# A change to a kernel

A Trainium2 kernel in raw Bass. Each change is traced through the code before it is run; then its result is given, and at the end why.

## The inputs

From the reference program:

~~~python
kernel_name = 'mk_vit_tower_d1_tok_img768_r4_859951'
~~~

The reference program's inputs, by name, type and shape:

~~~text
x: float32 [16, 3, 112, 112]
L0_tok_conv_w: float32 [192, 3, 16, 16]
L0_tok_conv_b: float32 [192]
L0_tok_pos_table: float32 [1024, 192]
L0_attn_W_Q: float32 [12, 192, 64]
L0_attn_b_Q: float32 [12, 64]
L0_attn_W_K: float32 [12, 192, 64]
L0_attn_b_K: float32 [12, 64]
L0_attn_W_V: float32 [12, 192, 64]
L0_attn_b_V: float32 [12, 64]
L0_attn_W_O: float32 [12, 64, 192]
L0_attn_b_O: float32 [192]
L0_ffn_gate_w: float32 [8, 192]
L0_ffn_w13: float32 [8, 1024, 192]
L0_ffn_w2: float32 [8, 192, 512]
L0_ffn_norm_w: float32 [8, 192]
~~~

## The kernel

This version passes the check below. Parts that the changes do not touch are left out, as marked.

~~~python
from contextlib import ExitStack
import numpy as np
import concourse.bass as bass
from concourse import mybir
IMAGES, CHANNELS, SIDE, PATCH = 16, 3, 112, 16
PER_SIDE = SIDE // PATCH
TOK = PER_SIDE * PER_SIDE
D = 192
DA, DR = 128, 64
HEADS, DH = 12, 64
QKV = HEADS * DH
HP = HEADS // 2
EXPERTS, TOPK, HID = 8, 2, 512
N = IMAGES * TOK
CAP = -(-5 * TOPK * N // (4 * EXPERTS))
GRID = 32
PT = 2 * TOK
PAIRS = IMAGES // 2
PH = 4
SLOT = 64
EVEN = TOK + 1
KC = CHANNELS * PATCH * PATCH // 128
STRIDE = 256
EROWS = (CAP + 1) // 2
EC = 2 * EROWS
JT = HID // 128
XW = D + 4
FAR = float(1 << 20)
LN_EPS, RMS_EPS = 1e-5, 1e-6
IGNORE = -100000.0
def vit_block(nc, patches, conv_w, w_qkv, w_o, w13, w2, by_column, by_row, before, blank, out):
    f32, f32r, bf16, u32 = mybir.dt.float32, mybir.dt.float32r, mybir.dt.bfloat16, mybir.dt.uint32
    ALU, ACT, AX = mybir.AluOpType, mybir.ActivationFunctionType, mybir.AxisListType
    slots = nc.dram_tensor("slots", [EXPERTS * STRIDE, XW], f32, kind="Internal").ap()
    with ExitStack() as ctx:
        def sb(name, shape, dt=f32):
            return ctx.enter_context(nc.sbuf_tensor(name, shape, dt))
        def sem(name):
            return ctx.enter_context(nc.semaphore(name))
# ... lines 40 to 45 left out
        bq, bk, bv = (columns[:, 128 + w * HP:128 + (w + 1) * HP] for w in range(3))
        gatew = columns[0:D // 2, 128 + 3 * HP:128 + 3 * HP + 2 * EXPERTS].rearrange("q (c e) -> q c e", c=2)
        mask = columns[:, 128 + 3 * HP + 2 * EXPERTS:]
        rowwise = sb("rowwise", [PT, 3 * D + TOPK * EXPERTS + PAIRS])
        posb, convb, bo = (rowwise[:, w * D:(w + 1) * D] for w in range(3))
        eno = rowwise[:, 3 * D:3 * D + TOPK * EXPERTS].rearrange("q (k e) -> q k e", k=TOPK)
        tno = rowwise[:, 3 * D + TOPK * EXPERTS:]
        earlier = sb("earlier", [PT, PT], bf16)
        ones = sb("ones", [PT, PT], bf16)
        mhalf = sb("mhalf", [PT, 1])
# ... lines 56 to 61 left out
        qT = sb("qT", [128, HP, PH, 2, SLOT])
        kB = sb("kB", [128, HP, PH, 2, 2, TOK])
# ... lines 64 to 87 left out
        row = sb("row", [PT, 2, TOPK, XW])
# ... lines 89 to 104 left out
        base = sb("base", [PT, 2, D])
        W13 = 2 * HID
        RAW = 2 * W13 + 2
        raw13 = [raw[:, j * RAW:(j + 1) * RAW] for j in range(2)]
        wo = raw[:, 0:HP * D].rearrange("q (c d) -> q c d", c=HP)
        wsp = wqkv[:].rearrange("q w s c n -> q (w s c n)")[:, 0:8 * W13].rearrange("q (j s c n) -> q j s c n", j=2, s=2, c=2)
        meta = sb("meta", [EROWS, EXPERTS, 2, 2])
        cwe = sb("cwe", [EROWS, 2, 2])
        toke = sb("toke", [EROWS, 2, 2], u32)
        zeA = sb("zeA", [128, 2, 2, EC], f32r)
        zeR = sb("zeR", [128, 2, EC], f32r)
        xflat = xp[:].rearrange("p a c t -> p (a c t)")
        w2s = xflat[:, 0:2 * JT * D].rearrange("p (j t d) -> p j t d", j=2, t=JT)
        xe = xflat[:, 2 * JT * D:2 * JT * D + 4 * XW].rearrange("p (j r d) -> p j r d", j=2, r=2)
        vflat = v[:].rearrange("p a n -> p (a n)")
        hT = vflat[:, 0:2 * JT * EC].rearrange("p (j t n) -> p j t n", j=2, t=JT)
        sg = vflat[:, 2 * JT * EC:2 * JT * EC + 4 * EC].rearrange("p (k n) -> p k n", k=4)
        ye = qT[:].rearrange("p a b c d -> p (a b c d)")[:, 0:4 * D].rearrange("p (j r d) -> p j r d", j=2, r=2)
        ps = ctx.enter_context(nc.psum_tensor("ps", [128, 8, 512], f32))
        ld_columns, ld_rowwise, ld_before, ld_wo, zeroed = (sem(x) for x in ("ld_columns", "ld_rowwise", "ld_before", "ld_wo", "zeroed"))
        ld_conv = [sem(f"ld_conv{j}") for j in range(2)]
        ld_x = [sem(f"ld_x{p}") for p in range(PH)]
        ld_qkv = [sem(f"ld_qkv{w}") for w in range(3)]
        ld_w = [sem(f"ld_w{j}") for j in range(2)]
        ld_d = [sem(f"ld_d{j}") for j in range(2)]
        ld_e = [sem(f"ld_e{j}") for j in range(2)]
# ... lines 131 to 140 left out
        y2T_ready, ssq_ready, rrms_ready, row_ready = (sem(x) for x in ("y2T_ready", "ssq_ready", "rrms_ready", "row_ready"))
# ... lines 142 to 145 left out
        based = [sem(f"based{a}") for a in range(2)]
        dve_seq, pool_seq = sem("dve_seq"), sem("pool_seq")
        et_done, gu_done, down_done = sem("et_done"), sem("gu_done"), sem("down_done")
        zehi_ready, zelo_ready, sg_ready, hT_ready = (sem(x) for x in ("zehi_ready", "zelo_ready", "sg_ready", "hT_ready"))
        ehi_ready, elo_ready, meta_ready, toke_ready, ye_ready = (sem(x) for x in ("ehi_ready", "elo_ready", "meta_ready", "toke_ready", "ye_ready"))
        added = [[sem(f"added{j}{r}") for r in range(2)] for j in range(2)]
        flushed = sem("flushed")
        held = sem("held")
        BIAS = 2
        counted = (et_done, gu_done, down_done, zehi_ready, zelo_ready, sg_ready, hT_ready, ehi_ready, elo_ready,
                   meta_ready, toke_ready, ye_ready, flushed)
        def at(per_expert, m, c, more=0):
            return 2 * per_expert * m + (BIAS + per_expert * c + more)
        CA = KC // 2
        FIRST, LAST = range(PH), range(PH, PAIRS)
        block = ctx.enter_context(nc.Block())
        def conv_bank(p):
            return PH + p if p < PH else 6
        def yt_bank(p):
            return p if p < PH else 7 if p < PAIRS - 2 else p % 2
        STEPS = range(-2, PAIRS + 2)
        def in_pairs(p):
            return 0 <= p < PAIRS
        def embedded(s):
            return (s + PH + 2,) if -2 <= s < 2 else ()
        @block.sync
        def _(sp):
            def load_w13(e, j):
                sp.dma_start(raw13[j], w13[e]).then_inc(ld_w[j], 16)
            def load_w2(e, j):
                sp.dma_start(w2s[:, j], w2[e]).then_inc(ld_d[j], 16)
            def load_slots(e, j):
                sp.dma_start(xe[:, j], slots[bass.ds(e * STRIDE, STRIDE), :].rearrange("(p two) d -> p two d", two=2)).then_inc(ld_e[j], 16)
            sp.dma_start(convw[:, 0:CA], conv_w[:, 0:CA]).then_inc(ld_conv[0], 16)
            sp.dma_start(xp[:, 0], patches[0]).then_inc(ld_x[0], 16)
            sp.dma_start(convw[:, CA:KC], conv_w[:, CA:KC]).then_inc(ld_conv[1], 16)
            for p in FIRST[1:]:
                sp.dma_start(xp[:, p], patches[p]).then_inc(ld_x[p], 16)
            for w in range(3):
                sp.dma_start(raw[:, w * 2 * QKV:(w + 1) * 2 * QKV], w_qkv[w]).then_inc(ld_qkv[w], 16)
            for c in counted:
                sp.sem_inc(c, BIAS)
            for p in FIRST:
                sp.wait_ge(conv_done, p + 1)
                sp.dma_start(xp[:, p], patches[PH + p]).then_inc(ld_x[p], 16)
            sp.wait_ge(wlo_ready, 1)
            sp.dma_start(wo, w_o).then_inc(ld_wo, 16)
            for e in range(EXPERTS):
                sp.dma_start(slots[e * STRIDE:(e + 1) * STRIDE, :], blank).then_inc(zeroed, 16)
            sp.dma_start(out[N:N + STRIDE, :], blank[:, 0:D]).then_inc(zeroed, 16)
            sp.wait_ge(wlo_ready, 3)
            sp.wait_ge(wo_ready, 1)
            sp.wait_ge(bo_done, 1)
            for j in range(2):
                load_w13(j, j)
            sp.wait_ge(conv_done, PAIRS)
            for j in range(2):
                load_w2(j, j)
            for p in range(PAIRS):
                sp.wait_ge(base_ready, p + 1)
                sp.dma_start(out[p * PT:(p + 1) * PT, :], base[:, p % 2, :]).then_inc(based[p % 2], 16)
            for a in range(2):
                for k in range(TOPK):
                    sp.wait_ge(scattered[a][k], 16 * PAIRS // 2)
            load_slots(0, 0)
            load_slots(1, 1)
            def reload(m, c, j):
                sp.wait_ge(elo_ready, at(1, m, c + 1))
                sp.wait_ge(zelo_ready, at(1, m, c + 1))
                load_w13(2 * m + c + 2, j)
                sp.wait_ge(et_done, at(1, m, c + 1))
                sp.wait_ge(meta_ready, at(1, m, c + 1))
                load_slots(2 * m + c + 2, j)
            def reload_w2(m, c, j):
                sp.wait_ge(down_done, at(2, m, c + 1))
                load_w2(2 * m + c + 2, j)
            reload(0, 0, 0)
            reload(0, 1, 1)
            with sp.Fori(0, EXPERTS // 2 - 2) as m:
                for j in range(2):
                    reload(m, 2 + j, j)
                    reload_w2(m, j, j)
            for j in range(2):
                reload_w2(EXPERTS // 2 - 2, j, j)
        @block.tensor
        def _(pe):
            mm = nc.tensor.matmul
# ... lines 233 to 286 left out
                    def tokens(t):
                        return t.rearrange("p a (i s) -> p (a i) s", i=2)[:, :, 0:EVEN]
# ... lines 289 to 361 left out
            def keep_busy(n, bank):
                for _ in range(n):
                    mm(ps[:, bank, :], filler[:, 0:128], filler[:], start=True, stop=True)
# ... lines 365 to 411 left out
            def transpose_x(e, j):
                for r in range(2):
                    c = r * EROWS
                    nc.tensor.transpose(ps[:, j, c:c + EROWS], xe[0:EROWS, j, r, 0:DA], ident[0:EROWS, 0:EROWS])
                    last = nc.tensor.transpose(ps[0:DR, j, EC + c:EC + c + EROWS], xe[0:EROWS, j, r, DA:D], ident[0:EROWS, 0:EROWS])
                last.then_inc(et_done, 1)
            def gate_up(m, c, j):
                pe.wait_ge(zehi_ready, at(1, m, c + 1))
                pe.wait_ge(elo_ready, at(1, m, c + 1))
                for jt in range(JT):
                    if c:
                        pe.wait_ge(hT_ready, at(JT, m, c, jt - 3))
                    for u in range(2):
                        o = ps[:, 2 + jt, u * EC:(u + 1) * EC]
                        w = slice(u * HID + 128 * jt, u * HID + 128 * (jt + 1))
                        mm(o, wsp[:, j, 0, 0, w], zeA[:, j, 0, :], start=True, stop=False)
                        mm(o, wsp[:, j, 1, 0, w], zeA[:, j, 0, :], start=False, stop=False)
                        if jt == 0 and u == 0:
                            pe.wait_ge(zelo_ready, at(1, m, c + 1))
                        mm(o, wsp[:, j, 0, 0, w], zeA[:, j, 1, :], start=False, stop=False)
                        mm(o, wsp[:, j, 0, 1, w], zeR[:, j, :], start=False, stop=False)
                        last = mm(o, wsp[:, j, 1, 1, w], zeR[:, j, :], start=False, stop=True)
                    last.then_inc(gu_done, 1)
            def down(m, c, j):
                pe.wait_ge(hT_ready, at(JT, m, c + 1))
                pe.wait_ge(ld_d[j], 16 * (m + 1))
                for r in range(2):
                    pe.wait_ge(ye_ready, at(2, m, c - 1, r + 1))
                    for jt in range(JT):
                        last = mm(ps[0:EROWS, 6 + r, 0:D], hT[:, j, jt, r * EROWS:(r + 1) * EROWS], w2s[:, j, jt, :],
                                  start=(jt == 0), stop=(jt == JT - 1))
                    last.then_inc(down_done, 1)
            for j in range(2):
                pe.wait_ge(ld_e[j], 16)
                transpose_x(j, j)
            keep_busy(4, 2)
            gate_up(0, 0, 0)
            with pe.Fori(0, EXPERTS // 2 - 1) as m:
                for j in range(2):
                    gate_up(m, 1 + j, 1 - j)
                    pe.wait_ge(ld_e[j], 16 * (m + 2))
                    pe.wait_ge(zelo_ready, at(1, m, 1 + j))
                    transpose_x(2 * m + 2 + j, j)
                    down(m, j, j)
            gate_up(EXPERTS // 2 - 1, 1, 1)
            for j in range(2):
                down(EXPERTS // 2 - 1, j, j)
        @block.scalar
        def _(act):
            A = nc.scalar.activation
            act.dma_start(columns[:], by_column).then_inc(ld_columns, 16)
            act.dma_start(rowwise[:], by_row).then_inc(ld_rowwise, 16)
            act.dma_start(earlier[:], before).then_inc(ld_before, 16)
            def y_hi(p):
                act.wait_ge(yt_done, p + 1)
                q, bank = p % PH, yt_bank(p)
                A(yA[:, 0, q, :].rearrange("q (i s) -> q i s", i=2)[:, :, 0:TOK], ps[:, bank, 0:PT].rearrange("q (i t) -> q i t", i=2), ACT.Copy)
                A(yR[0:DR, q, :].rearrange("q (i s) -> q i s", i=2)[:, :, 0:TOK], ps[0:DR, bank, 128:128 + PT].rearrange("q (i t) -> q i t", i=2),
                  ACT.Copy).then_inc(yhi_ready, 1)
            def queries_keys(half, some):
                for n in some:
                    w, hp = n // HP, n % HP
# ... lines 474 to 481 left out
            def split_qkv(w):
                act.wait_ge(ld_qkv[w], 16)
                A(wqkv[:, w, 0].rearrange("q c n -> q (c n)"), raw[:, 2 * QKV * w:2 * QKV * (w + 1)], ACT.Copy).then_inc(whi_ready, 1)
# ... lines 485 to 499 left out
            def exponentials(p):
                act.wait_ge(sx_ready, p + 1)
                if p >= 2:
                    act.wait_ge(pt_done, p - 1)
                A(prob[:, p % 2, :, 0:TOK], sm[:, p % 2], ACT.Exp).then_inc(exp_ready, 1)
            def values(p):
                act.wait_ge(v_done, p + 1)
                A(v[:, p % PH, :].rearrange("r (j n) -> r j n", j=2), ps[:, 2:4, 0:384], ACT.Copy).then_inc(v_ready, 1)
# ... lines 508 to 517 left out
            def rows(p):
                act.wait_ge(rrms_ready, p + 1)
                if p == 0:
                    act.wait_ge(ld_rowwise, 16)
                if p >= 2:
                    for k in range(TOPK):
                        act.wait_ge(scattered[p % 2][k], 16 * (p // 2))
                A(row[:, p % 2, :, 0:D], y2[:, p % PH, None, :].to_broadcast([PT, TOPK, D]), ACT.Copy, scale=rrms[:, p % 2:p % 2 + 1])
                A(row[:, p % 2, :, D + 1:D + 2], tno[:, p:p + 1, None].to_broadcast([PT, TOPK, 1]), ACT.Copy).then_inc(row_ready, 1)
            def transposed_y2(p):
                act.wait_ge(y2t_done, p + 1)
                if p >= 1:
                    act.wait_ge(lg_done, p)
                A(y2T[:], ps[0:D // 2, 7, 0:2 * PT].rearrange("q (c t) -> q c t", c=2), ACT.Copy).then_inc(y2T_ready, 1)
            split_qkv(0)
            act.wait_ge(y_zeroed, 1)
# ... lines 534 to 545 left out
            for s in STEPS:
# ... lines 547 to 568 left out
                if s == PH - 2:
                    queries_keys(1, range(2 * HP))
                    exponentials(s + 2)
            def split_hi(j, c):
                A(wsp[:, j, 0, c, :], raw13[j][:, c * W13:(c + 1) * W13], ACT.Copy).then_inc(ehi_ready, 1)
            def x_hi(m, c, j):
                act.wait_ge(et_done, at(1, m, c + 1))
                A(zeA[:, j, 0, :], ps[:, j, 0:EC], ACT.Copy, scale=raw13[j][:, 2 * W13:2 * W13 + 1])
                A(zeR[0:DR, j, :], ps[0:DR, j, EC:2 * EC], ACT.Copy, scale=raw13[j][0:DR, 2 * W13 + 1:2 * W13 + 2]).then_inc(zehi_ready, 1)
            def silu(m, c, jt):
                act.wait_ge(gu_done, at(JT, m, c, jt + 1))
                if c:
                    act.wait_ge(hT_ready, at(JT, m, c, jt - 3))
                A(sg[:, jt, :], ps[:, 2 + jt, 0:EC], ACT.Silu).then_inc(sg_ready, 1)
            def weigh(m, c, j):
                act.wait_ge(toke_ready, at(1, m, c + 1))
                act.wait_ge(flushed, at(1, m, c - 1))
                for r in range(2):
                    act.wait_ge(down_done, at(2, m, c, r + 1))
                    A(ye[0:EROWS, j, r, :], ps[0:EROWS, 6 + r, 0:D], ACT.Copy, scale=cwe[:, j, r:r + 1]).then_inc(ye_ready, 1)
            for j in range(2):
                act.wait_ge(ld_w[j], 16)
                for c in range(2):
                    split_hi(j, c)
            for j in range(2):
                x_hi(0, j, j)
            for jt in range(JT):
                silu(0, 0, jt)
            with act.Fori(0, EXPERTS // 2 - 1) as m:
                for j in range(2):
                    for jt in range(JT):
                        silu(m, 1 + j, jt)
                        if jt == 0:
                            act.wait_ge(ld_w[j], 16 * (m + 2))
                        if jt < 2:
                            split_hi(j, jt)
                    x_hi(m, 2 + j, j)
                    weigh(m, j, j)
            for jt in range(JT):
                silu(EXPERTS // 2 - 1, 1, jt)
            for j in range(2):
                weigh(EXPERTS // 2 - 1, j, j)
        @block.gpsimd
        def _(pool):
            P = nc.gpsimd
# ... lines 614 to 630 left out
            def norm(p):
                a = slice(p % 2, p % 2 + 1)
                pool.wait_ge(mv_ready, p + 1)
                power(rstd[:, a], ve[:, a], mv[:, p % 2, 1:2], 1.0, LN_EPS).then_inc(rstd_ready, 1)
            def biased(p):
                pool.wait_ge(y_ready, p + 1)
                pool.wait_ge(bo_ready, 1)
                P.tensor_tensor(h[:, p, :], h[:, p, :], bo[:], ALU.add).then_inc(hb_ready, 1)
            def shift(p):
                pool.wait_ge(smax_ready, p + 1)
                P.tensor_tensor(sm[:, p % 2], sm[:, p % 2], smax[:, p % 2, :, None].to_broadcast([128, HEADS, TOK]), ALU.subtract).then_inc(sx_ready, 1)
            def scatter(p):
                pool.wait_ge(row_ready, p + 1)
                pool.wait_ge(slot_ready, p + 1)
                if p == 0:
                    pool.wait_ge(zeroed, 16 * (EXPERTS + 1))
                for k in range(TOPK):
                    P.indirect_dma_start(slots, bass.IndirectOffsetOnAxis(slot[:, p % PH, k:k + 1], 0), row[:, p % 2, k, :], None,
                                         bounds_check=EXPERTS * STRIDE - 1, oob_is_err=False).then_inc(scattered[p % 2][k], 16)
            for p in FIRST:
                norm(p)
            for s in STEPS:
# ... lines 653 to 658 left out
                if in_pairs(s - 1):
                    a = slice((s - 1) % 2, (s - 1) % 2 + 1)
                    pool.wait_ge(mv2_ready, s)
                    power(rstd2[:, a], ve2[:, a], mv2[:, (s - 1) % 2, 1:2], 1.0, LN_EPS).then_inc(rstd2_ready, 1)
                    pool.wait_ge(ssq_ready, s)
                    power(rrms[:, a], msq[:, a], ssq[:, a], 1.0 / D, RMS_EPS / 4).then_inc(rrms_ready, 1)
                if in_pairs(s - 2):
                    pool.wait_ge(before_done, s - 1)
                    P.tensor_tensor(seen[:], seen[:], both[:, s % 2, :], ALU.add).then_inc(seen_ready, 1)
                    scatter(s - 2)
                if s == PH - 2:
                    shift(s + 2)
            for a in range(2):
                pool.wait_ge(based[a], 16 * PAIRS // 2)
            pool.wait_ge(zeroed, 16 * (EXPERTS + 1))
            with pool.Fori(0, EXPERTS // 2) as m:
                for j in range(2):
                    for r in range(2):
                        pool.wait_ge(ye_ready, at(2, m, j, r + 1))
                        pool.sem_inc(held, 1)
                        P.indirect_dma_start(out, bass.IndirectOffsetOnAxis(toke[:, j, r:r + 1], 0), ye[0:EROWS, j, r, :], None,
                                             bounds_check=N + STRIDE - 1, oob_is_err=True, compute_op=ALU.add).then_inc(added[j][r], 16)
                    for r in range(2):
                        pool.wait_ge(added[j][r], 16 * (m + 1))
                    pool.sem_inc(flushed, 1)
        @block.vector
        def _(dve):
            V = nc.vector
            n = 0
            def mark(ins):
                nonlocal n
                n += 1
                ins.then_inc(dve_seq, 1)
                return n
            def then(ins):
                dve.wait_ge(dve_seq, mark(ins))
            def embed(p):
# ... lines 696 to 708 left out
                def two(t):
                    return t.rearrange("q (i s) -> q i s", i=2)
# ... lines 711 to 713 left out
            def keys(half, some):
                for hp in some:
                    m = HP + hp
                    dve.wait_ge(qk_done, 2 * HP * half + m + 1)
                    o = ps[DH:128, (0, 1, 4, 5)[m % 4], 0:2 * PH * EVEN].rearrange("q (s t) -> q s t", t=EVEN)
                    V.tensor_scalar(kB[DH:128, hp].rearrange("q p i a t -> q (p i) a t")[:, :, 1, :], o[:, :, 0:TOK], bk[DH:128, hp:hp + 1], None,
                                    ALU.add).then_inc(k1_ready, 1)
            def soften(p):
                a = p % 2
                dve.wait_ge(s_done, p + 1)
                if p >= 2:
                    dve.wait_ge(exp_ready, p - 1)
                for b in range(2):
                    last = V.scalar_tensor_tensor(sm[:, a, 6 * b:6 * b + 6, :], ps[:, b, 0:3 * PT].rearrange("q (h t) -> q h t", t=TOK), DH ** -0.5,
                                                  mask[:, None, :].to_broadcast([128, 6, TOK]), ALU.mult, ALU.add)
                last.then_inc(sm_ready, 1)
                dve.wait_ge(sm_ready, p + 1)
                V.reduce_max(smax[:, a, :], sm[:, a], AX.X).then_inc(smax_ready, 1)
# ... lines 732 to 737 left out
            def outputs_lo(p):
                dve.wait_ge(zhi_ready, p + 1)
                V.tensor_tensor(zs[:, p % 2, 1].rearrange("q (b h) t -> q b (h t)", b=2), ps[:, 4:6, 0:3 * PT],
                                zs[:, p % 2, 0].rearrange("q (b h) t -> q b (h t)", b=2).bitcast(f32), ALU.subtract).then_inc(z_ready, 1)
            def norm2(p):
                dve.wait_ge(rstd2_ready, p + 1)
                V.tensor_scalar(y2[:, p % PH, :], h2[:, p % PH, :], mv2[:, p % 2, 0:1], rstd2[:, p % 2:p % 2 + 1], ALU.subtract, ALU.mult).then_inc(y2_ready, 1)
# ... lines 745 to 866 left out
                if s == PH - 2:
                    keys(1, range(HP))
                    soften(s + 2)
            def split_lo(m, c, j, half):
                dve.wait_ge(ehi_ready, at(2, m, c, half + 1))
                last = V.tensor_tensor(wsp[:, j, 1, half, :], raw13[j][:, half * W13:(half + 1) * W13], wsp[:, j, 0, half, :].bitcast(f32), ALU.subtract)
                if half:
                    last.then_inc(elo_ready, 1)
            def x_lo(m, c, j):
                dve.wait_ge(ld_e[j], 16 * (m + 1 + c // 2))
                dve.sem_inc(held, 1)
                V.tensor_copy(meta[:, 2 * m + c, :, :], xe[0:EROWS, j, :, D:D + 2]).then_inc(meta_ready, 1)
                dve.wait_ge(zehi_ready, at(1, m, c + 1))
                V.scalar_tensor_tensor(zeA[:, j, 1, :], ps[:, j, 0:EC], raw13[j][:, 2 * W13:2 * W13 + 1], zeA[:, j, 0, :].bitcast(f32), ALU.mult, ALU.subtract)
                V.scalar_tensor_tensor(zeR[DR:128, j, :], ps[0:DR, j, EC:2 * EC], raw13[j][0:DR, 2 * W13 + 1:2 * W13 + 2], zeR[0:DR, j, :].bitcast(f32),
                                       ALU.mult, ALU.subtract).then_inc(zelo_ready, 1)
            def gated(m, c, j, jt):
                dve.wait_ge(sg_ready, at(JT, m, c, jt + 1))
                V.tensor_tensor(hT[:, j, jt, :], sg[:, jt, :], ps[:, 2 + jt, EC:2 * EC], ALU.mult).then_inc(hT_ready, 1)
            def numbers(m, c, j):
                dve.wait_ge(ye_ready, at(2, m, c - 1))
                dve.wait_ge(flushed, at(1, m, c - 1))
                dve.sem_inc(held, 1)
                V.tensor_copy(cwe[:, j, :], meta[:, 2 * m + c, :, 0])
                V.tensor_copy(toke[:, j, :], meta[:, 2 * m + c, :, 1]).then_inc(toke_ready, 1)
            for j in range(2):
                for half in range(2):
                    split_lo(0, j, j, half)
            for j in range(2):
                x_lo(0, j, j)
            for jt in range(JT):
                gated(0, 0, 0, jt)
            with dve.Fori(0, EXPERTS // 2 - 1) as m:
                for j in range(2):
                    for jt in range(JT):
                        gated(m, 1 + j, 1 - j, jt)
                        if jt < 2:
                            split_lo(m, 2 + j, j, jt)
                    numbers(m, j, j)
                    x_lo(m, 2 + j, j)
            for jt in range(JT):
                gated(EXPERTS // 2 - 1, 1, 1, jt)
            for j in range(2):
                numbers(EXPERTS // 2 - 1, j, j)
def kernel(x, L0_tok_conv_w, L0_tok_conv_b, L0_tok_pos_table, L0_attn_W_Q, L0_attn_b_Q, L0_attn_W_K, L0_attn_b_K,
           L0_attn_W_V, L0_attn_b_V, L0_attn_W_O, L0_attn_b_O, L0_ffn_gate_w, L0_ffn_w13, L0_ffn_w2, L0_ffn_norm_w):
    import concourse.bacc as bacc
    from concourse.bass_utils import run_bass_kernel_spmd
    A = np.asarray
    px = A(x).reshape(PAIRS, 2, CHANNELS, PER_SIDE, PATCH, PER_SIDE, PATCH).transpose(0, 2, 4, 6, 1, 3, 5)
    px = px.reshape(PAIRS, KC, 128, PT).transpose(0, 2, 1, 3)
    cell = np.arange(PER_SIDE) * GRID // PER_SIDE
    ids = (cell[:, None] * GRID + cell).reshape(-1)
    pos = A(L0_tok_pos_table)[np.concatenate([ids, ids])]
    def rows(a):
        return np.broadcast_to(A(a).reshape(1, -1), (PT, A(a).size))
    def parts(w):
        return np.concatenate([w[:DA], np.concatenate([w[DA:], w[DA:]])], axis=1)
    def qkv(w):
        return parts(A(w).transpose(1, 0, 2).reshape(D, QKV))
    def head_bias(b):
        return A(b).reshape(HP, 128).T
    w13 = [np.concatenate([parts(A(L0_ffn_w13)[e].T), parts(A(L0_ffn_norm_w)[e][:, None])], axis=1) for e in range(EXPERTS)]
    blank = np.zeros((STRIDE, XW), np.float32)
    blank[:, D + 1] = N + np.arange(STRIDE)
    causal = np.zeros((128, TOK), np.float32)
    tri = np.where(np.arange(TOK)[:, None] >= np.arange(TOK), 0.0, IGNORE)
    causal[0:TOK], causal[SLOT:SLOT + TOK] = tri, tri
    gate = np.zeros((128, 2 * EXPERTS), np.float32)
    gate[0:D // 2] = A(L0_ffn_gate_w).T.reshape(2, D // 2, EXPERTS).transpose(1, 0, 2).reshape(D // 2, 2 * EXPERTS)
    arrays = {
        "patches": px,
        "conv_w": A(L0_tok_conv_w).reshape(D, KC, 128).transpose(2, 1, 0),
        "w_qkv": np.stack([qkv(L0_attn_W_Q), qkv(L0_attn_W_K), qkv(L0_attn_W_V)]),
        "w_o": A(L0_attn_W_O).reshape(HP, 128, D).transpose(1, 0, 2),
        "w13": np.stack(w13),
        "w2": A(L0_ffn_w2).transpose(0, 2, 1).reshape(EXPERTS, JT, 128, D).transpose(0, 2, 1, 3),
        "by_column": np.concatenate([np.eye(128, dtype=np.float32), head_bias(L0_attn_b_Q), head_bias(L0_attn_b_K), head_bias(L0_attn_b_V), gate, causal], axis=1),
        "by_row": np.concatenate([pos, rows(L0_tok_conv_b), rows(L0_attn_b_O), rows(np.tile(np.arange(EXPERTS, dtype=np.float32), TOPK)),
                                  np.arange(N, dtype=np.float32).reshape(PAIRS, PT).T], axis=1),
        "before": np.triu(np.ones((PT, PT), np.float32), 1).astype(mybir.dt.np(mybir.dt.bfloat16)),
        "blank": blank,
    }
    nc = bacc.Bacc("TRN2", target_bir_lowering=False, num_devices=1)
    feed, args = {}, []
    for name, a in arrays.items():
        feed[name] = np.ascontiguousarray(a)
        args.append(nc.dram_tensor(name, feed[name].shape, mybir.dt.from_np(feed[name].dtype), kind="ExternalInput").ap())
    out = nc.dram_tensor("out", (N + STRIDE, D), mybir.dt.float32, kind="ExternalOutput").ap()
    vit_block(nc, *args, out)
    got = run_bass_kernel_spmd(nc, [feed], core_ids=[0])
    return got.results[0]["out"][:N].reshape(IMAGES, TOK, D)
~~~

## The check

Each version is built for the chip and then run in the instruction-level simulator with its race detector on. The run must end, and the outputs must be finite and agree with the reference within bounds. A version can fail by a data race, a semaphore race, a deadlock, NaN or inf, wrong values, a read of memory that it has not written, or a refusal by the build. The simulator fills memory that was never written with NaN and refuses most reads of bytes that still belong to an earlier tile.

## Change 1, to the kernel above

~~~diff
--- before.py
+++ after.py
@@ -25,13 +25,18 @@
 EC = 2 * EROWS
 JT = HID // 128
 XW = D + 4
+LAID = 112
+PER = N // LAID
+HALVES = ((0, 4 * D), (4 * D, PER * D))
 FAR = float(1 << 20)
 LN_EPS, RMS_EPS = 1e-5, 1e-6
 IGNORE = -100000.0
-def vit_block(nc, patches, conv_w, w_qkv, w_o, w13, w2, by_column, by_row, before, blank, out):
+def vit_block(nc, patches, conv_w, w_qkv, w_o, w13, w2, by_column, by_row, before, blank, zeros, out):
     f32, f32r, bf16, u32 = mybir.dt.float32, mybir.dt.float32r, mybir.dt.bfloat16, mybir.dt.uint32
     ALU, ACT, AX = mybir.AluOpType, mybir.ActivationFunctionType, mybir.AxisListType
     slots = nc.dram_tensor("slots", [EXPERTS * STRIDE, XW], f32, kind="Internal").ap()
+    parts = nc.dram_tensor("parts", [TOPK * N + STRIDE, D], f32, kind="Internal").ap()
+    bases = nc.dram_tensor("bases", [N, D], f32, kind="Internal").ap()
     with ExitStack() as ctx:
         def sb(name, shape, dt=f32):
             return ctx.enter_context(nc.sbuf_tensor(name, shape, dt))
@@ -46,10 +51,10 @@
         bq, bk, bv = (columns[:, 128 + w * HP:128 + (w + 1) * HP] for w in range(3))
         gatew = columns[0:D // 2, 128 + 3 * HP:128 + 3 * HP + 2 * EXPERTS].rearrange("q (c e) -> q c e", c=2)
         mask = columns[:, 128 + 3 * HP + 2 * EXPERTS:]
-        rowwise = sb("rowwise", [PT, 3 * D + TOPK * EXPERTS + PAIRS])
+        rowwise = sb("rowwise", [PT, 3 * D + TOPK * EXPERTS + TOPK * PAIRS])
         posb, convb, bo = (rowwise[:, w * D:(w + 1) * D] for w in range(3))
         eno = rowwise[:, 3 * D:3 * D + TOPK * EXPERTS].rearrange("q (k e) -> q k e", k=TOPK)
-        tno = rowwise[:, 3 * D + TOPK * EXPERTS:]
+        tno = rowwise[:, 3 * D + TOPK * EXPERTS:].rearrange("q (p k) -> q p k", k=TOPK)
         earlier = sb("earlier", [PT, PT], bf16)
         ones = sb("ones", [PT, PT], bf16)
         mhalf = sb("mhalf", [PT, 1])
@@ -108,9 +113,8 @@
         raw13 = [raw[:, j * RAW:(j + 1) * RAW] for j in range(2)]
         wo = raw[:, 0:HP * D].rearrange("q (c d) -> q c d", c=HP)
         wsp = wqkv[:].rearrange("q w s c n -> q (w s c n)")[:, 0:8 * W13].rearrange("q (j s c n) -> q j s c n", j=2, s=2, c=2)
-        meta = sb("meta", [EROWS, EXPERTS, 2, 2])
-        cwe = sb("cwe", [EROWS, 2, 2])
-        toke = sb("toke", [EROWS, 2, 2], u32)
+        cwe = sb("cwe", [EROWS, EXPERTS, 2])
+        toke = sb("toke", [EROWS, EXPERTS, 2], u32)
         zeA = sb("zeA", [128, 2, 2, EC], f32r)
         zeR = sb("zeR", [128, 2, EC], f32r)
         xflat = xp[:].rearrange("p a c t -> p (a c t)")
@@ -119,7 +123,11 @@
         vflat = v[:].rearrange("p a n -> p (a n)")
         hT = vflat[:, 0:2 * JT * EC].rearrange("p (j t n) -> p j t n", j=2, t=JT)
         sg = vflat[:, 2 * JT * EC:2 * JT * EC + 4 * EC].rearrange("p (k n) -> p k n", k=4)
-        ye = qT[:].rearrange("p a b c d -> p (a b c d)")[:, 0:4 * D].rearrange("p (j r d) -> p j r d", j=2, r=2)
+        qflat = qT[:].rearrange("p a b c d -> p (a b c d)")
+        ye = qflat[:, 0:4 * D].rearrange("p (j r d) -> p j r d", j=2, r=2)
+        kflat = kB[:].rearrange("q h p i a t -> q (h p i a t)")
+        acc = kflat[0:LAID, 0:PER * D]
+        part = kflat[0:LAID, PER * D:3 * PER * D].rearrange("q (k n) -> q k n", k=TOPK)
         ps = ctx.enter_context(nc.psum_tensor("ps", [128, 8, 512], f32))
         ld_columns, ld_rowwise, ld_before, ld_wo, zeroed = (sem(x) for x in ("ld_columns", "ld_rowwise", "ld_before", "ld_wo", "zeroed"))
         ld_conv = [sem(f"ld_conv{j}") for j in range(2)]
@@ -147,15 +155,11 @@
         dve_seq, pool_seq = sem("dve_seq"), sem("pool_seq")
         et_done, gu_done, down_done = sem("et_done"), sem("gu_done"), sem("down_done")
         zehi_ready, zelo_ready, sg_ready, hT_ready = (sem(x) for x in ("zehi_ready", "zelo_ready", "sg_ready", "hT_ready"))
-        ehi_ready, elo_ready, meta_ready, toke_ready, ye_ready = (sem(x) for x in ("ehi_ready", "elo_ready", "meta_ready", "toke_ready", "ye_ready"))
-        added = [[sem(f"added{j}{r}") for r in range(2)] for j in range(2)]
-        flushed = sem("flushed")
-        held = sem("held")
-        BIAS = 2
-        counted = (et_done, gu_done, down_done, zehi_ready, zelo_ready, sg_ready, hT_ready, ehi_ready, elo_ready,
-                   meta_ready, toke_ready, ye_ready, flushed)
-        def at(per_expert, m, c, more=0):
-            return 2 * per_expert * m + (BIAS + per_expert * c + more)
+        ehi_ready, elo_ready, toke_ready, ye_ready = (sem(x) for x in ("ehi_ready", "elo_ready", "toke_ready", "ye_ready"))
+        sent = [[sem(f"sent{j}{r}") for r in range(2)] for j in range(2)]
+        ld_base = sem("ld_base")
+        ld_part = [[sem(f"ld_part{k}{b}") for b in range(2)] for k in range(TOPK)]
+        summed_ready, stored = sem("summed_ready"), sem("stored")
         CA = KC // 2
         FIRST, LAST = range(PH), range(PH, PAIRS)
         block = ctx.enter_context(nc.Block())
@@ -183,8 +187,6 @@
                 sp.dma_start(xp[:, p], patches[p]).then_inc(ld_x[p], 16)
             for w in range(3):
                 sp.dma_start(raw[:, w * 2 * QKV:(w + 1) * 2 * QKV], w_qkv[w]).then_inc(ld_qkv[w], 16)
-            for c in counted:
-                sp.sem_inc(c, BIAS)
             for p in FIRST:
                 sp.wait_ge(conv_done, p + 1)
                 sp.dma_start(xp[:, p], patches[PH + p]).then_inc(ld_x[p], 16)
@@ -192,7 +194,7 @@
             sp.dma_start(wo, w_o).then_inc(ld_wo, 16)
             for e in range(EXPERTS):
                 sp.dma_start(slots[e * STRIDE:(e + 1) * STRIDE, :], blank).then_inc(zeroed, 16)
-            sp.dma_start(out[N:N + STRIDE, :], blank[:, 0:D]).then_inc(zeroed, 16)
+            sp.dma_start(parts[0:TOPK * N, :].rearrange("(q n) d -> q (n d)", q=LAID), zeros).then_inc(zeroed, 16)
             sp.wait_ge(wlo_ready, 3)
             sp.wait_ge(wo_ready, 1)
             sp.wait_ge(bo_done, 1)
@@ -203,30 +205,37 @@
                 load_w2(j, j)
             for p in range(PAIRS):
                 sp.wait_ge(base_ready, p + 1)
-                sp.dma_start(out[p * PT:(p + 1) * PT, :], base[:, p % 2, :]).then_inc(based[p % 2], 16)
+                sp.dma_start(bases[p * PT:(p + 1) * PT, :], base[:, p % 2, :]).then_inc(based[p % 2], 16)
             for a in range(2):
                 for k in range(TOPK):
                     sp.wait_ge(scattered[a][k], 16 * PAIRS // 2)
             load_slots(0, 0)
             load_slots(1, 1)
-            def reload(m, c, j):
-                sp.wait_ge(elo_ready, at(1, m, c + 1))
-                sp.wait_ge(zelo_ready, at(1, m, c + 1))
-                load_w13(2 * m + c + 2, j)
-                sp.wait_ge(et_done, at(1, m, c + 1))
-                sp.wait_ge(meta_ready, at(1, m, c + 1))
-                load_slots(2 * m + c + 2, j)
-            def reload_w2(m, c, j):
-                sp.wait_ge(down_done, at(2, m, c + 1))
-                load_w2(2 * m + c + 2, j)
-            reload(0, 0, 0)
-            reload(0, 1, 1)
-            with sp.Fori(0, EXPERTS // 2 - 2) as m:
-                for j in range(2):
-                    reload(m, 2 + j, j)
-                    reload_w2(m, j, j)
+            for a in range(2):
+                sp.wait_ge(based[a], 16 * PAIRS // 2)
+            sp.dma_start(acc, bases.rearrange("(q n) d -> q (n d)", q=LAID)).then_inc(ld_base, 16)
+            for e in range(EXPERTS - 2):
+                j = e % 2
+                sp.wait_ge(elo_ready, e + 1)
+                sp.wait_ge(zelo_ready, e + 1)
+                load_w13(e + 2, j)
+                sp.wait_ge(et_done, e + 1)
+                sp.wait_ge(toke_ready, e + 1)
+                load_slots(e + 2, j)
+                if e >= 1:
+                    sp.wait_ge(down_done, 2 * e)
+                    load_w2(e + 1, 1 - j)
+            sp.wait_ge(down_done, 2 * (EXPERTS - 2))
+            load_w2(EXPERTS - 1, 1)
             for j in range(2):
-                reload_w2(EXPERTS // 2 - 2, j, j)
+                for r in range(2):
+                    sp.wait_ge(sent[j][r], 16 * EXPERTS // 2)
+            for b, (lo, hi) in enumerate(HALVES):
+                sp.dma_start(part[:, 0, lo:hi], parts[0:N, :].rearrange("(q n) d -> q (n d)", q=LAID)[:, lo:hi]).then_inc(ld_part[0][b], 16)
+            for b, (lo, hi) in enumerate(HALVES):
+                sp.wait_ge(summed_ready, b + 1)
+                sp.dma_start(out.rearrange("(q n) d -> q (n d)", q=LAID)[:, lo:hi], acc[:, lo:hi]).then_inc(stored, 16)
+            sp.wait_ge(stored, 32)
         @block.tensor
         def _(pe):
             mm = nc.tensor.matmul
@@ -415,47 +424,48 @@
                     nc.tensor.transpose(ps[:, j, c:c + EROWS], xe[0:EROWS, j, r, 0:DA], ident[0:EROWS, 0:EROWS])
                     last = nc.tensor.transpose(ps[0:DR, j, EC + c:EC + c + EROWS], xe[0:EROWS, j, r, DA:D], ident[0:EROWS, 0:EROWS])
                 last.then_inc(et_done, 1)
-            def gate_up(m, c, j):
-                pe.wait_ge(zehi_ready, at(1, m, c + 1))
-                pe.wait_ge(elo_ready, at(1, m, c + 1))
+            def gate_up(e):
+                j = e % 2
+                pe.wait_ge(zehi_ready, e + 1)
+                pe.wait_ge(elo_ready, e + 1)
                 for jt in range(JT):
-                    if c:
-                        pe.wait_ge(hT_ready, at(JT, m, c, jt - 3))
+                    if e >= 1:
+                        pe.wait_ge(hT_ready, JT * (e - 1) + jt + 1)
                     for u in range(2):
                         o = ps[:, 2 + jt, u * EC:(u + 1) * EC]
                         w = slice(u * HID + 128 * jt, u * HID + 128 * (jt + 1))
                         mm(o, wsp[:, j, 0, 0, w], zeA[:, j, 0, :], start=True, stop=False)
                         mm(o, wsp[:, j, 1, 0, w], zeA[:, j, 0, :], start=False, stop=False)
                         if jt == 0 and u == 0:
-                            pe.wait_ge(zelo_ready, at(1, m, c + 1))
+                            pe.wait_ge(zelo_ready, e + 1)
                         mm(o, wsp[:, j, 0, 0, w], zeA[:, j, 1, :], start=False, stop=False)
                         mm(o, wsp[:, j, 0, 1, w], zeR[:, j, :], start=False, stop=False)
                         last = mm(o, wsp[:, j, 1, 1, w], zeR[:, j, :], start=False, stop=True)
                     last.then_inc(gu_done, 1)
-            def down(m, c, j):
-                pe.wait_ge(hT_ready, at(JT, m, c + 1))
-                pe.wait_ge(ld_d[j], 16 * (m + 1))
+            def down(e):
+                j = e % 2
+                pe.wait_ge(hT_ready, JT * (e + 1))
+                pe.wait_ge(ld_d[j], 16 * (e // 2 + 1))
                 for r in range(2):
-                    pe.wait_ge(ye_ready, at(2, m, c - 1, r + 1))
+                    if e >= 1:
+                        pe.wait_ge(ye_ready, 2 * (e - 1) + r + 1)
                     for jt in range(JT):
                         last = mm(ps[0:EROWS, 6 + r, 0:D], hT[:, j, jt, r * EROWS:(r + 1) * EROWS], w2s[:, j, jt, :],
                                   start=(jt == 0), stop=(jt == JT - 1))
                     last.then_inc(down_done, 1)
-            for j in range(2):
-                pe.wait_ge(ld_e[j], 16)
-                transpose_x(j, j)
+            for e in range(2):
+                pe.wait_ge(ld_e[e], 16)
+                transpose_x(e, e)
             keep_busy(4, 2)
-            gate_up(0, 0, 0)
-            with pe.Fori(0, EXPERTS // 2 - 1) as m:
-                for j in range(2):
-                    gate_up(m, 1 + j, 1 - j)
-                    pe.wait_ge(ld_e[j], 16 * (m + 2))
-                    pe.wait_ge(zelo_ready, at(1, m, 1 + j))
-                    transpose_x(2 * m + 2 + j, j)
-                    down(m, j, j)
-            gate_up(EXPERTS // 2 - 1, 1, 1)
-            for j in range(2):
-                down(EXPERTS // 2 - 1, j, j)
+            gate_up(0)
+            for e in range(EXPERTS):
+                if e + 1 < EXPERTS:
+                    gate_up(e + 1)
+                if e + 2 < EXPERTS:
+                    pe.wait_ge(ld_e[e % 2], 16 * (e // 2 + 2))
+                    pe.wait_ge(zelo_ready, e + 1)
+                    transpose_x(e + 2, e % 2)
+                down(e)
         @block.scalar
         def _(act):
             A = nc.scalar.activation
@@ -523,7 +533,7 @@
                     for k in range(TOPK):
                         act.wait_ge(scattered[p % 2][k], 16 * (p // 2))
                 A(row[:, p % 2, :, 0:D], y2[:, p % PH, None, :].to_broadcast([PT, TOPK, D]), ACT.Copy, scale=rrms[:, p % 2:p % 2 + 1])
-                A(row[:, p % 2, :, D + 1:D + 2], tno[:, p:p + 1, None].to_broadcast([PT, TOPK, 1]), ACT.Copy).then_inc(row_ready, 1)
+                A(row[:, p % 2, :, D + 1:D + 2], tno[:, p, :, None], ACT.Copy).then_inc(row_ready, 1)
             def transposed_y2(p):
                 act.wait_ge(y2t_done, p + 1)
                 if p >= 1:
@@ -571,43 +581,48 @@
                     exponentials(s + 2)
             def split_hi(j, c):
                 A(wsp[:, j, 0, c, :], raw13[j][:, c * W13:(c + 1) * W13], ACT.Copy).then_inc(ehi_ready, 1)
-            def x_hi(m, c, j):
-                act.wait_ge(et_done, at(1, m, c + 1))
+            def x_hi(e):
+                j = e % 2
+                act.wait_ge(et_done, e + 1)
                 A(zeA[:, j, 0, :], ps[:, j, 0:EC], ACT.Copy, scale=raw13[j][:, 2 * W13:2 * W13 + 1])
                 A(zeR[0:DR, j, :], ps[0:DR, j, EC:2 * EC], ACT.Copy, scale=raw13[j][0:DR, 2 * W13 + 1:2 * W13 + 2]).then_inc(zehi_ready, 1)
-            def silu(m, c, jt):
-                act.wait_ge(gu_done, at(JT, m, c, jt + 1))
-                if c:
-                    act.wait_ge(hT_ready, at(JT, m, c, jt - 3))
+            def silu(e, jt):
+                act.wait_ge(gu_done, JT * e + jt + 1)
+                if e >= 1:
+                    act.wait_ge(hT_ready, JT * (e - 1) + jt + 1)
                 A(sg[:, jt, :], ps[:, 2 + jt, 0:EC], ACT.Silu).then_inc(sg_ready, 1)
-            def weigh(m, c, j):
-                act.wait_ge(toke_ready, at(1, m, c + 1))
-                act.wait_ge(flushed, at(1, m, c - 1))
+            def weigh(e):
+                j = e % 2
+                act.wait_ge(toke_ready, e + 1)
                 for r in range(2):
-                    act.wait_ge(down_done, at(2, m, c, r + 1))
-                    A(ye[0:EROWS, j, r, :], ps[0:EROWS, 6 + r, 0:D], ACT.Copy, scale=cwe[:, j, r:r + 1]).then_inc(ye_ready, 1)
+                    if e >= 2:
+                        act.wait_ge(sent[j][r], 16 * (e // 2))
+                    act.wait_ge(down_done, 2 * e + r + 1)
+                    A(ye[0:EROWS, j, r, :], ps[0:EROWS, 6 + r, 0:D], ACT.Copy, scale=cwe[:, e, r:r + 1]).then_inc(ye_ready, 1)
             for j in range(2):
                 act.wait_ge(ld_w[j], 16)
                 for c in range(2):
                     split_hi(j, c)
+            for e in range(2):
+                x_hi(e)
+            for jt in range(JT):
+                silu(0, jt)
+            for e in range(EXPERTS):
+                if e + 1 < EXPERTS:
+                    for jt in range(JT):
+                        silu(e + 1, jt)
+                        if e + 2 < EXPERTS and jt < 2:
+                            if jt == 0:
+                                act.wait_ge(ld_w[e % 2], 16 * (e // 2 + 2))
+                            split_hi(e % 2, jt)
+                if e + 2 < EXPERTS:
+                    x_hi(e + 2)
+                weigh(e)
             for j in range(2):
-                x_hi(0, j, j)
-            for jt in range(JT):
-                silu(0, 0, jt)
-            with act.Fori(0, EXPERTS // 2 - 1) as m:
-                for j in range(2):
-                    for jt in range(JT):
-                        silu(m, 1 + j, jt)
-                        if jt == 0:
-                            act.wait_ge(ld_w[j], 16 * (m + 2))
-                        if jt < 2:
-                            split_hi(j, jt)
-                    x_hi(m, 2 + j, j)
-                    weigh(m, j, j)
-            for jt in range(JT):
-                silu(EXPERTS // 2 - 1, 1, jt)
-            for j in range(2):
-                weigh(EXPERTS // 2 - 1, j, j)
+                for r in range(2):
+                    act.wait_ge(sent[j][r], 16 * EXPERTS // 2)
+            for b, (lo, hi) in enumerate(HALVES):
+                act.dma_start(part[:, 1, lo:hi], parts[N:2 * N, :].rearrange("(q n) d -> q (n d)", q=LAID)[:, lo:hi]).then_inc(ld_part[1][b], 16)
         @block.gpsimd
         def _(pool):
             P = nc.gpsimd
@@ -668,19 +683,12 @@
                     scatter(s - 2)
                 if s == PH - 2:
                     shift(s + 2)
-            for a in range(2):
-                pool.wait_ge(based[a], 16 * PAIRS // 2)
-            pool.wait_ge(zeroed, 16 * (EXPERTS + 1))
-            with pool.Fori(0, EXPERTS // 2) as m:
-                for j in range(2):
-                    for r in range(2):
-                        pool.wait_ge(ye_ready, at(2, m, j, r + 1))
-                        pool.sem_inc(held, 1)
-                        P.indirect_dma_start(out, bass.IndirectOffsetOnAxis(toke[:, j, r:r + 1], 0), ye[0:EROWS, j, r, :], None,
-                                             bounds_check=N + STRIDE - 1, oob_is_err=True, compute_op=ALU.add).then_inc(added[j][r], 16)
-                    for r in range(2):
-                        pool.wait_ge(added[j][r], 16 * (m + 1))
-                    pool.sem_inc(flushed, 1)
+            for e in range(EXPERTS):
+                for r in range(2):
+                    pool.wait_ge(toke_ready, e + 1)
+                    pool.wait_ge(ye_ready, 2 * e + r + 1)
+                    P.indirect_dma_start(parts, bass.IndirectOffsetOnAxis(toke[:, e, r:r + 1], 0), ye[0:EROWS, e % 2, r, :], None,
+                                         bounds_check=TOPK * N + STRIDE - 1, oob_is_err=True).then_inc(sent[e % 2][r], 16)
         @block.vector
         def _(dve):
             V = nc.vector
@@ -867,47 +875,44 @@
                 if s == PH - 2:
                     keys(1, range(HP))
                     soften(s + 2)
-            def split_lo(m, c, j, half):
-                dve.wait_ge(ehi_ready, at(2, m, c, half + 1))
+            def split_lo(e, half):
+                j = e % 2
+                dve.wait_ge(ehi_ready, 2 * e + half + 1)
                 last = V.tensor_tensor(wsp[:, j, 1, half, :], raw13[j][:, half * W13:(half + 1) * W13], wsp[:, j, 0, half, :].bitcast(f32), ALU.subtract)
                 if half:
                     last.then_inc(elo_ready, 1)
-            def x_lo(m, c, j):
-                dve.wait_ge(ld_e[j], 16 * (m + 1 + c // 2))
-                dve.sem_inc(held, 1)
-                V.tensor_copy(meta[:, 2 * m + c, :, :], xe[0:EROWS, j, :, D:D + 2]).then_inc(meta_ready, 1)
-                dve.wait_ge(zehi_ready, at(1, m, c + 1))
+            def x_lo(e):
+                j = e % 2
+                dve.wait_ge(ld_e[j], 16 * (e // 2 + 1))
+                V.tensor_copy(cwe[:, e, :], xe[0:EROWS, j, :, D])
+                V.tensor_copy(toke[:, e, :], xe[0:EROWS, j, :, D + 1]).then_inc(toke_ready, 1)
+                dve.wait_ge(zehi_ready, e + 1)
                 V.scalar_tensor_tensor(zeA[:, j, 1, :], ps[:, j, 0:EC], raw13[j][:, 2 * W13:2 * W13 + 1], zeA[:, j, 0, :].bitcast(f32), ALU.mult, ALU.subtract)
                 V.scalar_tensor_tensor(zeR[DR:128, j, :], ps[0:DR, j, EC:2 * EC], raw13[j][0:DR, 2 * W13 + 1:2 * W13 + 2], zeR[0:DR, j, :].bitcast(f32),
                                        ALU.mult, ALU.subtract).then_inc(zelo_ready, 1)
-            def gated(m, c, j, jt):
-                dve.wait_ge(sg_ready, at(JT, m, c, jt + 1))
-                V.tensor_tensor(hT[:, j, jt, :], sg[:, jt, :], ps[:, 2 + jt, EC:2 * EC], ALU.mult).then_inc(hT_ready, 1)
-            def numbers(m, c, j):
-                dve.wait_ge(ye_ready, at(2, m, c - 1))
-                dve.wait_ge(flushed, at(1, m, c - 1))
-                dve.sem_inc(held, 1)
-                V.tensor_copy(cwe[:, j, :], meta[:, 2 * m + c, :, 0])
-                V.tensor_copy(toke[:, j, :], meta[:, 2 * m + c, :, 1]).then_inc(toke_ready, 1)
-            for j in range(2):
+            def gated(e, jt):
+                dve.wait_ge(sg_ready, JT * e + jt + 1)
+                V.tensor_tensor(hT[:, e % 2, jt, :], sg[:, jt, :], ps[:, 2 + jt, EC:2 * EC], ALU.mult).then_inc(hT_ready, 1)
+            for e in range(2):
                 for half in range(2):
-                    split_lo(0, j, j, half)
-            for j in range(2):
-                x_lo(0, j, j)
+                    split_lo(e, half)
+            for e in range(2):
+                x_lo(e)
             for jt in range(JT):
-                gated(0, 0, 0, jt)
-            with dve.Fori(0, EXPERTS // 2 - 1) as m:
-                for j in range(2):
-                    for jt in range(JT):
-                        gated(m, 1 + j, 1 - j, jt)
-                        if jt < 2:
-                            split_lo(m, 2 + j, j, jt)
-                    numbers(m, j, j)
-                    x_lo(m, 2 + j, j)
-            for jt in range(JT):
-                gated(EXPERTS // 2 - 1, 1, 1, jt)
-            for j in range(2):
-                numbers(EXPERTS // 2 - 1, j, j)
+                gated(0, jt)
+            for e in range(EXPERTS - 1):
+                for jt in range(JT):
+                    gated(e + 1, jt)
+                    if e + 2 < EXPERTS and jt < 2:
+                        split_lo(e + 2, jt)
+                if e + 2 < EXPERTS:
+                    x_lo(e + 2)
+            dve.wait_ge(ld_base, 16)
+            for b, (lo, hi) in enumerate(HALVES):
+                dve.wait_ge(ld_part[0][b], 16)
+                then(V.tensor_tensor(acc[:, lo:hi], acc[:, lo:hi], part[:, 0, lo:hi], ALU.add))
+                dve.wait_ge(ld_part[1][b], 16)
+                V.tensor_tensor(acc[:, lo:hi], acc[:, lo:hi], part[:, 1, lo:hi], ALU.add).then_inc(summed_ready, 1)
 def kernel(x, L0_tok_conv_w, L0_tok_conv_b, L0_tok_pos_table, L0_attn_W_Q, L0_attn_b_Q, L0_attn_W_K, L0_attn_b_K,
            L0_attn_W_V, L0_attn_b_V, L0_attn_W_O, L0_attn_b_O, L0_ffn_gate_w, L0_ffn_w13, L0_ffn_w2, L0_ffn_norm_w):
     import concourse.bacc as bacc
@@ -928,7 +933,7 @@
         return A(b).reshape(HP, 128).T
     w13 = [np.concatenate([parts(A(L0_ffn_w13)[e].T), parts(A(L0_ffn_norm_w)[e][:, None])], axis=1) for e in range(EXPERTS)]
     blank = np.zeros((STRIDE, XW), np.float32)
-    blank[:, D + 1] = N + np.arange(STRIDE)
+    blank[:, D + 1] = TOPK * N + np.arange(STRIDE)
     causal = np.zeros((128, TOK), np.float32)
     tri = np.where(np.arange(TOK)[:, None] >= np.arange(TOK), 0.0, IGNORE)
     causal[0:TOK], causal[SLOT:SLOT + TOK] = tri, tri
@@ -943,16 +948,17 @@
         "w2": A(L0_ffn_w2).transpose(0, 2, 1).reshape(EXPERTS, JT, 128, D).transpose(0, 2, 1, 3),
         "by_column": np.concatenate([np.eye(128, dtype=np.float32), head_bias(L0_attn_b_Q), head_bias(L0_attn_b_K), head_bias(L0_attn_b_V), gate, causal], axis=1),
         "by_row": np.concatenate([pos, rows(L0_tok_conv_b), rows(L0_attn_b_O), rows(np.tile(np.arange(EXPERTS, dtype=np.float32), TOPK)),
-                                  np.arange(N, dtype=np.float32).reshape(PAIRS, PT).T], axis=1),
+                                  np.arange(TOPK * N, dtype=np.float32).reshape(TOPK, PAIRS, PT).transpose(2, 1, 0).reshape(PT, PAIRS * TOPK)], axis=1),
         "before": np.triu(np.ones((PT, PT), np.float32), 1).astype(mybir.dt.np(mybir.dt.bfloat16)),
         "blank": blank,
+        "zeros": np.zeros((LAID, TOPK * N * D // LAID), np.float32),
     }
     nc = bacc.Bacc("TRN2", target_bir_lowering=False, num_devices=1)
     feed, args = {}, []
     for name, a in arrays.items():
         feed[name] = np.ascontiguousarray(a)
         args.append(nc.dram_tensor(name, feed[name].shape, mybir.dt.from_np(feed[name].dtype), kind="ExternalInput").ap())
-    out = nc.dram_tensor("out", (N + STRIDE, D), mybir.dt.float32, kind="ExternalOutput").ap()
+    out = nc.dram_tensor("out", (N, D), mybir.dt.float32, kind="ExternalOutput").ap()
     vit_block(nc, *args, out)
     got = run_bass_kernel_spmd(nc, [feed], core_ids=[0])
-    return got.results[0]["out"][:N].reshape(IMAGES, TOK, D)
+    return got.results[0]["out"].reshape(IMAGES, TOK, D)
~~~

### Trace

1. The diff in order.
- Constants `LAID`=112, `PER`=7, `HALVES`=(0,768),(768,1344); new input `zeros`; DRAM `parts` [1824,192] and `bases` [784,192].
- `rowwise` grows by 8 columns; `tno` becomes [q,p,k].
- `meta` goes; `cwe` and `toke` hold one entry per expert; `acc` and `part` alias `kB`.
- Semaphores `meta_ready`, `added`, `flushed`, `held` and the BIAS go; `sent`, `ld_base`, `ld_part`, `summed_ready`, `stored` come.
- sync: zeroes `parts`, stores `bases`, unrolled reloads, final loads and stores.
- tensor, scalar, vector: expert loops unrolled, with absolute counts.
- gpsimd: plain scatter into `parts`, no waits between experts.
- vector: final sums. Host: token numbers k*N+t, blanks from 1568, `out` is (784,192).

2. Shapes. N=784, CAP=245, EROWS=123, EC=246. `zeros` is (112, 1568*192/112=2688) and `parts[0:1568]` as 112 rows is 14*192=2688. `bases` and `out` give 7*192=1344. `kB` holds 6*4*2*2*49=4704 floats per partition; `acc` plus `part` end at 3*1344=4032. `arrays` ends with before, blank, zeros, matching the signature. All fit.

3. Space. Per partition `meta` frees 128 bytes, `cwe` and `toke` add 48 each and `rowwise` 32: net zero. Semaphores grow by 4 (seven new against removed `meta_ready`, `flushed`, `held`, while `sent` replaces `added`).

4. Token numbers. The host array (TOPK,PAIRS,PT) transposed to (PT,PAIRS,TOPK) puts k*784+98p+q at column 2p+k, as `rearrange("q (p k) -> q p k")` reads it. `tno[:, p, :, None]` is [98,2,1], equal to `row[:, p % 2, :, D + 1:D + 2]`. The largest number, 1823, is exact in fp32 and equals `bounds_check=TOPK * N + STRIDE - 1`.

5. Can a zeroing write land after a scatter into `parts`? `zeroed` receives 8+1 DMAs, and `scatter(0)` waits `16 * (EXPERTS + 1)`=144, all nine. The expert scatters follow on the same gpsimd stream. Closed by that wait.

6. May `acc` be loaded while `kB` is still read? The load waits both `based` at 64, so `base_ready` reached 8. Pair 7's base follows its attention, through `s_done`, softmax and output. Residual and scores lines are partly left out, but the printed `soften` waits `s_done`, and the pipeline's data flow places scores before the base. The `part` loads come later still. `ye` on `qT` is written after `down_done`, as late as before.

7. Reload on sync. e=0: `elo_ready`≥1, `zelo_ready`≥1, w13 of expert 2 into raw 0; `et_done`≥1, `toke_ready`≥1, slots 2. e=1: experts 3 loaded, then `down_done`≥2 and w2 of expert 2 into slot 0. e=5: `down_done`≥10 and w2 of expert 6 into slot 0. Afterwards `down_done`≥12 and expert 7 into slot 1. Each w2 slot's last reader is complete: experts 0 to 4, then 5. `toke_ready` follows both reads of `xe` columns on the vector engine, so it replaces `meta_ready`.

8. Is there a cycle? Tensor e=0: `gate_up(1)`, then `ld_e[0]`≥32 (sync e=0, needing only the preludes), `transpose_x(2)`, `down(0)`. Scalar e=0: `silu(1,0)`, `ld_w[0]`≥32 from sync e=0, both halves, `x_hi(2)` on `et_done`≥3, `weigh(0)` on `down_done`≥1. Vector e=0: `gated(1)`, `split_lo(2)` on `ehi_ready`≥5 and 6, `x_lo(2)`. Tensor e=1: `gate_up(2)` has its three inputs; `ld_e[1]`≥32 comes from sync e=1 before its `down_done` wait; `down(1)` waits `ye_ready`≥1 from `weigh(0)`. Middle trip e=3: `down(3)` wants `ld_d[1]`≥32, which sync e=2 issues after `down_done`≥4. Last: `down(7)` wants `ld_d[1]`≥64, loaded after `down_done`≥12. No cycle.

9. The removed `numbers` held waits on `ye_ready` and `flushed`. Does anything guard `hT`? `gated(e+2)` overwrites the buffer that `down(e)` reads. It waits `sg_ready`, which follows `gu_done` of `gate_up(e+2)`, issued after `down(e)`; the Trainium skill's TensorE page says matmuls complete in program order. Closed. `cwe` and `toke` are never reused, so their old guards have nothing left to protect.

10. `ye` reuse. `weigh(2)` waits `sent[0][r]`≥16, `weigh(7)` waits `sent[1][r]`≥48, each before the overwrite. Two DMAs on one `sent` semaphore are never in flight together, because the later one waits for its `ye`. Counts close.

11. Other buffers. Load of `raw13` follows `elo_ready` and `zelo_ready`, covering scalar readers through `ehi_ready` and `zehi_ready`. `split_hi` for expert 2 follows `gu_done`≥5, so `gate_up(0)` has finished with `wsp` and `zeA` slot 0. PSUM banks 0,1 wait `zelo_ready`; banks 2-5 wait `hT_ready`; banks 6,7 wait `ye_ready`. The `weigh` scale read follows `toke_ready`, placed on the later of two in-order vector writes.

12. Do unordered scatters collide in `parts`? Real rows carry distinct k*N+t, so they never repeat. Blank rows do: slot 245 lies above CAP in every expert, so every r=1 scatter writes row 1568+245=1813. Experts e and e+1 have no wait between them: `sent` orders only e and e+2. The Trainium skill's DMA page says two DMAs through the same engine are not ordered, even on the same queue, without a wait on the first one's completion semaphore. So an actual overlapping write pair exists, in a row nobody reads, and both writes carry zero (blank input, zero weight). Whether the detector resolves indirect destinations to rows is not shown. The passing code's `scatter` also issues unordered indirect writes into one tensor, so a whole-tensor view would already have objected; a row-exact view would object only here. This stays open as a risk.

13. Final sum. Sync waits all four `sent` at 64 and loads `part[:, 0]`; scalar does likewise for `part[:, 1]`. Vector waits `ld_base`, then each `ld_part`; the first add goes through `then`, whose `dve_seq` wait orders the second add's read of `acc`. `summed_ready` 1 and 2 release the stores, and `stored`≥32 takes the full total. Unrouted choices read zeros from step 5. The result is base plus both parts, the former sum up to rounding. All operands start at partition 0 in SBUF.

14. Weighing. Values, counts and reuse guards close on the printed lines. The riskiest new access for the values is the plain scatter into `parts`, closed by distinct k*N+t rows and by the `zeroed` and `sent` waits. The one leftover is the dump-row overlap between neighbouring experts, harmless to the output and possible as a race report. The forecast is a pass, with a data race as the alternative.

Verdict before the run: it passes the check (chance of passing: 72 in 100).

### Result

The version failed with a data race.

~~~text
RaceCondition: Single-core race (core 0)
WRITE(parts) without proper synchronization with prior op WRITE(parts) that updates sent00 to 16, but this WRITE only waited on sent00 >= 0. Both are SDMA packets (numbered per (queue, engine) ring, over the whole run, in the order their producers registered them): prior is packet #16 on SWDGE queue 0 (qPoolDynamic) engine 1; current is packet #18 on SWDGE queue 0 (qPoolDynamic) engine 7: different SDMA engines of one queue, and nothing but a waited semaphore orders packets across engines. Remedy: wait the earlier DMA's semaphore before issuing the later one, or keep every packet of one destin [cut]
Prior Instruction I-2401 :  PL DMACopy out=[dt.float32@parts_set:[[192, 1824], [1, 192]]] in=[dt.float32@qT_set:[[3072, 123], [1, 192]], dt.uint32@toke_set:[[16, 123], [1, 1]], R[Pool_val_1823_2399]] queue=qPoolDynamic mode=Copy oob_is_err=True cce_op=AluOpType.bypass single_packet=False ant_dge_precooked=False  update:S[sent00]+=16
Current Instruction I-2411 :  PL DMACopy out=[dt.float32@parts_set:[[192, 1824], [1, 192]]] in=[dt.float32@qT_set+384:[[3072, 123], [1, 192]], dt.uint32@toke_set+2:[[16, 123], [1, 1]], R[Pool_val_1823_2409]] queue=qPoolDynamic mode=Copy oob_is_err=True cce_op=AluOpType.bypass single_packet=False ant_dge_precooked=False  update:S[sent10]+=16
~~~

## Trying a fix

Step 12 named it: neighbouring experts share dump rows and no wait orders them. I-2401 (`sent00`, expert 0) and I-2411 (`sent10`, expert 1) are both r=0, so even unfilled slots collide too. Disjoint dump rows per expert cure it without restoring the waits between experts.

~~~diff
--- before.py
+++ after.py
@@ -36,5 +36,5 @@
     ALU, ACT, AX = mybir.AluOpType, mybir.ActivationFunctionType, mybir.AxisListType
     slots = nc.dram_tensor("slots", [EXPERTS * STRIDE, XW], f32, kind="Internal").ap()
-    parts = nc.dram_tensor("parts", [TOPK * N + STRIDE, D], f32, kind="Internal").ap()
+    parts = nc.dram_tensor("parts", [TOPK * N + EXPERTS * STRIDE, D], f32, kind="Internal").ap()
     bases = nc.dram_tensor("bases", [N, D], f32, kind="Internal").ap()
     with ExitStack() as ctx:
@@ -194,5 +194,5 @@
             sp.dma_start(wo, w_o).then_inc(ld_wo, 16)
             for e in range(EXPERTS):
-                sp.dma_start(slots[e * STRIDE:(e + 1) * STRIDE, :], blank).then_inc(zeroed, 16)
+                sp.dma_start(slots[e * STRIDE:(e + 1) * STRIDE, :], blank[e * STRIDE:(e + 1) * STRIDE, :]).then_inc(zeroed, 16)
             sp.dma_start(parts[0:TOPK * N, :].rearrange("(q n) d -> q (n d)", q=LAID), zeros).then_inc(zeroed, 16)
             sp.wait_ge(wlo_ready, 3)
@@ -689,5 +689,5 @@
                     pool.wait_ge(ye_ready, 2 * e + r + 1)
                     P.indirect_dma_start(parts, bass.IndirectOffsetOnAxis(toke[:, e, r:r + 1], 0), ye[0:EROWS, e % 2, r, :], None,
-                                         bounds_check=TOPK * N + STRIDE - 1, oob_is_err=True).then_inc(sent[e % 2][r], 16)
+                                         bounds_check=TOPK * N + EXPERTS * STRIDE - 1, oob_is_err=True).then_inc(sent[e % 2][r], 16)
         @block.vector
         def _(dve):
@@ -933,6 +933,6 @@
         return A(b).reshape(HP, 128).T
     w13 = [np.concatenate([parts(A(L0_ffn_w13)[e].T), parts(A(L0_ffn_norm_w)[e][:, None])], axis=1) for e in range(EXPERTS)]
-    blank = np.zeros((STRIDE, XW), np.float32)
-    blank[:, D + 1] = TOPK * N + np.arange(STRIDE)
+    blank = np.zeros((EXPERTS * STRIDE, XW), np.float32)
+    blank[:, D + 1] = TOPK * N + np.arange(EXPERTS * STRIDE)
     causal = np.zeros((128, TOK), np.float32)
     tri = np.where(np.arange(TOK)[:, None] >= np.arange(TOK), 0.0, IGNORE)
~~~

Slot s of expert e now starts with row 1568+256e+s, so no two scatters name one row. `parts` grows to 3616 rows; the largest number, 3615, equals the bound and is exact in fp32. The nine `zeroed` DMAs and SBUF stay as they were. The final loads read only rows below 1568. A fault behind this one, such as the reuse of `kB` for `acc`, remains possible but less likely than a pass. Chance of passing: 85 in 100.

The patched version passed the check.

The run confirms that `parts` with separate dump rows per expert passes; the patched version was not run on a chip. The patch cures the fault and adds no wait, so neighbouring experts' scatters may still be in flight together, on rows that are now disjoint. It gives up only DRAM: `blank` grows to 2048 rows and `parts` to 3616. Two sets of dump rows, chosen by `e % 2`, look sufficient, since `sent` already orders experts e and e+2 for each r, and the two r name different slots; that smaller form was not run.

## Why change 1 failed

The rule is in the message and in the Trainium skill's DMA page: sharing a queue does not order writes that may be spread over several DMA engines; a waited completion semaphore does. The old kernel shared dump rows too, but `pool.wait_ge(added[j][r], 16 * (m + 1))` came before the next expert.

On a chip the output would be unharmed: both writes hold zero, and the loads read only `parts[0:N]` and `parts[N:2 * N]`.

The trace in hindsight. Step 12 reached the cause: "So an actual overlapping write pair exists". It left the pair open as a risk; step 14 then called it "harmless to the output" and forecast a pass. Harmlessness does not meet the check, which fails a version for two unordered writes to the same memory, whatever they carry.

Step 12 had also worked out what would decide it. The passing `scatter` issues unordered indirect writes into `slots`, so a detector that treats the whole tensor as written would have objected there. That left the row-exact reading, under which the step's own pair in row 1813 already predicts failure.

The step also counted too few rows. It named only slot 245, while a slot blank in two neighbouring experts collides whatever its index, even slots included. With 1568 choices over 8 experts, 196 on average against CAP 245, such slots are likely. Step 14's "distinct k*N+t rows" covers real tokens only.

To carry over. When a change drops the completion waits between indirect scatters into one DRAM tensor, list the padding rows as well as the real ones: a dump row named by two unordered scatters is a race for this checker, even if both write zero and nobody reads it.
